# A change to a kernel

A Trainium2 kernel in Tile for eight cores. Each change is traced through the code before it is run; then its result is given, and at the end why.

## The inputs

From the reference program:

~~~python
kernel_name = 'mk_seq_postln_d1_jaxref_r8_615207'
_drawn_inputs = setup_float32
def setup_float32(seed: int=0):
    np.random.seed(seed)
    _w = jnp.asarray
    def _L0_attn_setup():
        import jax, jax.numpy as jnp
        import numpy as np
        from jax import lax
        D_MODEL = 128
        N_HEADS = 8
        D_HEAD = 64
        D_INNER = N_HEADS * D_HEAD
        B, T = (4, 512)
        LN_EPS = 1e-05
        NORM_EPS = 1e-12
        key = jax.random.key(0)
        ks = jax.random.split(key, 6)
        s_proj = (2.0 / (D_MODEL + D_INNER)) ** 0.5
        x = jax.random.normal(ks[0], (B, T, D_MODEL), jnp.float32)
        Wq = jax.random.normal(ks[1], (D_MODEL, D_INNER), jnp.float32) * s_proj
        Wk = jax.random.normal(ks[2], (D_MODEL, D_INNER), jnp.float32) * s_proj
        Wv = jax.random.normal(ks[3], (D_MODEL, D_INNER), jnp.float32) * s_proj
        Wa = jax.random.normal(ks[4], (D_MODEL, D_INNER), jnp.float32) * s_proj
        ba = jnp.full((D_INNER,), 3.0, jnp.float32)
        Wo = jax.random.normal(ks[5], (D_INNER, D_MODEL), jnp.float32) * s_proj
        gamma = jnp.ones((D_MODEL,), jnp.float32)
        beta = jnp.zeros((D_MODEL,), jnp.float32)
        return {'x': x, 'Wq': Wq, 'Wk': Wk, 'Wv': Wv, 'Wa': Wa, 'ba': ba, 'Wo': Wo, 'gamma': gamma, 'beta': beta}
    _L0_attn_in = _L0_attn_setup()
    def _L0_ffn_setup():
        import jax, jax.numpy as jnp
        import numpy as np
        H = 128
        F = 512
        E = 8
        K = 2
        B, S = (2, 128)
        key = jax.random.key(0)
        k0, k1, k2, k3, k4 = jax.random.split(key, 5)
        s = 0.02
        x = jax.random.normal(k0, (B, S, H), dtype=jnp.float32)
        Wr = jax.random.normal(k1, (E, H), dtype=jnp.float32) * s
        W1 = jax.random.normal(k2, (E, H, F), dtype=jnp.float32) * s
        W3 = jax.random.normal(k3, (E, H, F), dtype=jnp.float32) * s
        W2 = jax.random.normal(k4, (E, F, H), dtype=jnp.float32) * s
        return {'x': x, 'Wr': Wr, 'W1': W1, 'W2': W2, 'W3': W3}
    _L0_ffn_in = _L0_ffn_setup()
    _d = {'L0_attn_x': _L0_attn_in['x'], 'L0_attn_Wq': _L0_attn_in['Wq'], 'L0_attn_Wk': _L0_attn_in['Wk'], 'L0_attn_Wv': _L0_attn_in['Wv'], 'L0_attn_Wa': _L0_attn_in['Wa'], 'L0_attn_ba': _L0_attn_in['ba'], 'L0_attn_Wo': _L0_attn_in['Wo'], 'L0_attn_gamma': _L0_attn_in['gamma'], 'L0_attn_beta': _L0_attn_in['beta'], 'L0_ffn_Wr': _L0_ffn_in['Wr'], 'L0_ffn_W1': _L0_ffn_in['W1'], 'L0_ffn_W2': _L0_ffn_in['W2'], 'L0_ffn_W3': _L0_ffn_in['W3']}
    _x0 = _d['L0_attn_x']
    _d['L0_attn_x'] = jax.random.normal(jax.random.fold_in(jax.random.key(0), 1), (16, 256, 128), dtype=_x0.dtype)
    del _x0
    return _d
def setup_float32(seed=0):
    import zlib
    import numpy as np
    out = dict(_drawn_inputs(seed))
    spreads = {'L0_attn_ba': (3.0, 0.2), 'L0_attn_gamma': (1.0, 0.2), 'L0_attn_beta': (0.0, 0.1)}
    factors = {'L0_ffn_Wr': 7.781, 'L0_ffn_W1': 6.858, 'L0_ffn_W2': 6.834, 'L0_ffn_W3': 6.823}
    for name, (base, spread) in spreads.items():
        noise = np.random.default_rng([zlib.crc32(name.encode()), seed]).standard_normal(out[name].shape)
        drawn = base * np.exp(spread * noise) if base else spread * noise
        out[name] = jnp.asarray(drawn.astype(out[name].dtype))
    for name, factor in factors.items():
        out[name] = (out[name] * factor).astype(out[name].dtype)
    return out
def setup_inputs():
    return {k: jnp.asarray(v).astype(jnp.bfloat16) for k, v in setup_float32(0).items()}
~~~

## The kernel

This version passes the check below.

~~~python
import numpy as np
import concourse.bass as bass
import concourse.tile as tile
from concourse import mybir
F32 = mybir.dt.float32
F32R = mybir.dt.float32r
F16 = mybir.dt.float16
BF = mybir.dt.bfloat16
ALU = mybir.AluOpType
ACTF = mybir.ActivationFunctionType
LN2 = 0.6931471805599453
def input_shard_spec():
    return {"L0_attn_x": (("core_a", "core_b", "hbm"), None, None)}
def _consts():
    p = np.arange(128)[:, None]
    f = np.arange(128)[None, :]
    ident = (p == f).astype(np.float32)
    cmask = (f >= p).astype(np.float32)
    m0 = -(p > f).astype(np.float32)
    m1 = (p <= f).astype(np.float32)
    row0 = np.broadcast_to(p == 0, (128, 128)).astype(np.float32)
    hind = np.stack([(p[:, 0] < 64), (p[:, 0] >= 64)], axis=1).astype(np.float32)
    return np.concatenate([ident, row0, m0, m1, cmask, hind], axis=1)
def kernel(tc, ins, outs):
    nc = tc.nc
    out = outs[0]
    x = ins["L0_attn_x"]
    V, S, G, T, Y = nc.vector, nc.scalar, nc.gpsimd, nc.tensor, nc.sync
    c16n = _consts()
    import ml_dtypes
    c16d = nc.inline_tensor(c16n.astype(ml_dtypes.bfloat16))
    with (
        tc.sbuf_pool(name="const", bufs=1) as cp,
        tc.sbuf_pool(name="work", bufs=1) as wp,
        tc.sbuf_pool(name="rot", bufs=3) as rp,
        tc.psum_pool(name="ps", bufs=1) as pp,
    ):
        A0, A1, A2, A3, B0, B1, B2, C0 = ("a0", "a1", "a2", "a3", "b0", "b1", "b2", "c0")
        def bank(tag, shape, name, dt=F32):
            return pp.tile(shape, dt, name=name, tag=tag)
        act_seen = {6: [], 18: []}
        act_load = {}
        def act(tbl, *a, **k):
            r = S.activation(*a, **k)
            if tbl in act_load:
                tc.add_manual_dep(r.ins, act_load[tbl].ins.name,
                                  mybir.DependencyInfo(mybir.DependencyClass.NoSync, mybir.DependencyReason.DATA),
                                  reason="table")
            act_seen.setdefault(tbl, []).append(r)
            return r
        def load_table(tbl, name, after):
            r = S.preload_act_table_set(name)
            for q in act_seen.get(after, []):
                tc.add_manual_dep(r.ins, q.ins.name,
                                  mybir.DependencyInfo(mybir.DependencyClass.NoSync, mybir.DependencyReason.DATA),
                                  reason="table")
            act_load[tbl] = r
        xt = wp.tile([128, 4, 128], BF, name="xt")
        for b in range(2):
            Y.dma_start(out=xt[:, 2 * b:2 * b + 2, :], in_=x[b, :, :].rearrange("(c p) d -> p c d", p=128))
        c16 = cp.tile([128, 642], BF, name="c16")
        S.dma_start(out=c16[:], in_=c16d[:, :])
        load_table(6, "natural_log_exp_and_others", None)
        gb = cp.tile([128, 2], BF, name="gb")
        Y.dma_start(out=gb[:, 0:1], in_=ins["L0_attn_gamma"][:].rearrange("(p o) -> p o", o=1))
        Y.dma_start(out=gb[:, 1:2], in_=ins["L0_attn_beta"][:].rearrange("(p o) -> p o", o=1))
        ba = cp.tile([128, 512], BF, name="ba")
        V.memset(ba[:].bitcast(mybir.dt.uint32), 0)
        Y.dma_start(out=ba[0:1, :], in_=ins["L0_attn_ba"][:].rearrange("(o f) -> o f", o=1))
        wr = cp.tile([8, 128], BF, name="wr")
        Y.dma_start(out=wr[:], in_=ins["L0_ffn_Wr"][:, :])
        wts = {}
        for n in ("Wa", "Wk", "Wv", "Wq"):
            wts[n] = cp.tile([128, 512], F32R, name=n)
            G.dma_start(out=wts[n][:], in_=ins["L0_attn_" + n][:, :])
        wa, wk, wq, wv = (wts[n] for n in ("Wa", "Wk", "Wq", "Wv"))
        wo = cp.tile([128, 4, 128], F32R, name="wo")
        last = G.dma_start(out=wo[:], in_=ins["L0_attn_Wo"][:, :].rearrange("(i p) d -> p i d", p=128))
        w1 = cp.tile([128, 8, 512], BF, name="w1")
        w3 = cp.tile([128, 8, 512], BF, name="w3")
        w2 = cp.tile([128, 8, 4, 128], BF, name="w2")
        with tc.issue_after(last.ins):
            for h in range(2):
                e2 = slice(4 * h, 4 * h + 4)
                G.dma_start(out=w1[:, e2, :], in_=ins["L0_ffn_W1"][e2, :, :].rearrange("e p f -> p e f"))
                G.dma_start(out=w3[:, e2, :], in_=ins["L0_ffn_W3"][e2, :, :].rearrange("e p f -> p e f"))
                G.dma_start(out=w2[:, e2, :, :], in_=ins["L0_ffn_W2"][e2, :, :].rearrange("e (p c) d -> p e c d", c=4))
        identb, row0 = c16[:, 0:128], c16[:, 128:256]
        cmask = c16[:, 512:640]
        hind = c16[:, 640:642]
        idf = cp.tile([128, 128], F32, name="idf")
        V.tensor_copy(idf[:], identb)
        identf = idf[:]
        eps = cp.tile([128, 1], F32, name="eps")
        V.memset(eps[:], 1e-5)
        c8 = cp.tile([128, 1], F32, name="c8")
        V.memset(c8[:], 8.0 * LN2)
        zt = cp.tile([128, 512], BF, name="zt")
        V.memset(zt[:].bitcast(mybir.dt.uint32), 0)
        warm = bank(C0, [128, 512], "warm")
        for _ in range(11):
            T.matmul(warm[:], zt[:, 0:128], zt[:], start=True, stop=True)
        mcum = cp.tile([128, 2, 128], F16, name="mcum")
        V.tensor_copy(mcum[:].rearrange("p a b -> p (a b)"), c16[:, 256:512])
        gbf = cp.tile([128, 2], F32, name="gbf")
        V.tensor_copy(gbf[:], gb[:])
        wrT = cp.tile([128, 8], BF, name="wrT")
        id16 = cp.tile([128, 128], F16, name="id16")
        V.tensor_copy(id16[:], identb)
        def newton_rsqrt(y, var, n):
            v = rp.tile([128, n], F32, name="nv")
            t = rp.tile([128, n], F32, name="nt")
            V.tensor_scalar(v[:], var, 1e-5, None, ALU.add)
            V.tensor_scalar(y[:].bitcast(mybir.dt.int32), v[:].bitcast(mybir.dt.int32), -0.5, 1597463007.0, ALU.mult, ALU.add)
            for _ in range(3):
                V.scalar_tensor_tensor(t[:], y[:], -0.5, y[:], ALU.mult, ALU.mult)
                V.tensor_tensor(t[:], t[:], v[:], ALU.mult)
                V.scalar_tensor_tensor(y[:], t[:], 1.5, y[:], ALU.add, ALU.mult)
        vz = []
        for b in range(2):
            t = wp.tile([128, 2, 4, 4, 64], F32R, name=f"vz{b}")
            (V if b == 0 else G).memset(t[:, :, :, 1:3, :].bitcast(F32), 0.0)
            vz.append(t)
        st_all = {}
        def stats(name, src, n=2):
            st = rp.tile([128, n, 6], F32, name="st")
            mv = rp.tile([128, n, 2], F32, name="mv")
            rs = rp.tile([128, n], F32, name="rs")
            for j in range(n):
                V.bn_stats(st[:, j, :], src[:, j, :])
            for j in range(n):
                V.bn_aggr(mv[:, j, :], st[:, j, :])
            if name == "l0":
                act(6, rs[:], mv[:, :, 1], ACTF.Ln, bias=eps[:])
                act(6, rs[:], rs[:], ACTF.Exp, scale=-0.5)
            else:
                newton_rsqrt(rs, mv[:, :, 1], n)
            return mv, rs
        D = [dict() for _ in range(2)]
        def busy(ap, n=1):
            for _ in range(n):
                T.matmul(ap, zt[:, 0:128], zt[:], start=True, stop=True, skip_group_check=True)
        def ln0(b):
            d = D[b]
            x_b = xt[:, 2 * b:2 * b + 2, :]
            mv, rs = stats("l0", x_b)
            xh = wp.tile([128, 2, 128], F32, name=f"xh{b}")
            for j in range(2):
                V.tensor_scalar(xh[:, j, :], x_b[:, j, :], mv[:, j, 0:1], rs[:, j:j + 1], ALU.subtract, ALU.mult)
            d["xh"] = xh
        def front(b, banks):
            d = D[b]
            nb = [0]
            def nxt(shape, name):
                nb[0] += 1
                return bank(banks[(nb[0] - 1) % len(banks)], shape, name)
            xhT = nxt([128, 2, 128], "xhT")
            for j in range(2):
                T.transpose(xhT[:, j, :], d["xh"][:, j, :], identf)
            xnT = wp.tile([128, 256], F32R, name=f"xnT{b}")
            V.tensor_scalar(xnT[:], xhT[:].rearrange("p a b -> p (a b)"), gbf[:, 0:1], gbf[:, 1:2], ALU.mult, ALU.add)
            yield
            sp = wp.tile([128, 2, 512], F16, name=f"sp{b}")
            for j in range(2):
                zp = nxt([128, 512], "zp")
                T.matmul(zp[:], row0, ba[:], start=True, stop=False)
                T.matmul(zp[:], xnT[:, 128 * j:128 * (j + 1)], wa[:], start=False, stop=True)
                u = rp.tile([128, 512], F32, name="u")
                act(6, u[:], zp[:], ACTF.Exp, scale=-1.0)
                act(6, sp[:, j, :], u[:], ACTF.Ln, bias=1.0)
            yield
            kh = wp.tile([128, 4, 256], F32R, name=f"kh{b}")
            qh = wp.tile([128, 4, 256], F32R, name=f"qh{b}")
            ksqs = []
            for ip in range(2):
                isl = slice(2 * ip, 2 * ip + 2)
                Pp = nxt([128, 2, 256], "Pp")
                if b == 0:
                    busy(Pp[:], 2 if ip == 0 else 1)
                for k in range(2):
                    i = 2 * ip + k
                    for j in range(2):
                        T.matmul(Pp[:, k, 128 * j:128 * (j + 1)], sp[:, j, 128 * i:128 * (i + 1)], mcum[:, j, :], start=True, stop=True)
                em = rp.tile([128, 2, 256], F32, name="em")
                act(6, em[:], Pp[:], ACTF.Exp)
                ep = rp.tile([128, 2, 256], F32, name="ep")
                act(6, ep[:], Pp[:], ACTF.Exp, scale=-1.0)
                yield
                kp = nxt([128, 2, 256], "kp")
                for k in range(2):
                    i = 2 * ip + k
                    T.matmul(kp[:, k, :], wk[:, 128 * i:128 * (i + 1)], xnT[:], start=True, stop=True)
                ksq = rp.tile([128, 2, 256], BF, name="ksq")
                act(6, ksq[:], kp[:], ACTF.Square)
                ksqs.append(ksq)
                V.tensor_tensor(kh[:, isl, :], kp[:], em[:], ALU.mult)
                qp = nxt([128, 2, 256], "qp")
                if b == 0:
                    busy(qp[:], 2)
                for k in range(2):
                    i = 2 * ip + k
                    T.matmul(qp[:, k, :], wq[:, 128 * i:128 * (i + 1)], xnT[:], start=True, stop=True)
                V.tensor_tensor(qh[:, isl, :], qp[:], ep[:], ALU.mult)
                yield
            d.update(kh=kh, qh=qh)
            ss = nxt([128, 2, 8], "ss")
            for ip in range(2):
                for k in range(2):
                    i = 2 * ip + k
                    for j in range(2):
                        T.matmul(ss[:, j, 2 * i:2 * i + 2], ksqs[ip][:, k, 128 * j:128 * (j + 1)], hind, start=True, stop=True)
            rn = wp.tile([128, 2, 8], F32, name=f"rn{b}")
            V.tensor_scalar(rn[:], ss[:], 1e-24, None, ALU.max)
            act(6, rn[:], rn[:], ACTF.Ln, scale=65536.0)
            act(6, rn[:], rn[:], ACTF.Exp, scale=-0.5, bias=c8[:])
            for j in range(2):
                vp = nxt([128, 4, 2, 64], "vp")
                if b == 0:
                    busy(vp[:], 2)
                T.matmul(vp[:].rearrange("p a b c -> p (a b c)"), xnT[:, 128 * j:128 * (j + 1)], wv[:], start=True, stop=True)
                V.tensor_tensor(vz[b][:, j, :, ::3, :], vp[:],
                                rn[:, j, :].rearrange("p (i two o) -> p i two o", two=2, o=1).broadcast_to([128, 4, 2, 64]),
                                ALU.mult)
            yield
        cm = cmask.rearrange("p (o f) -> p o f", o=1).broadcast_to([128, 2, 128])
        def score(b, sbanks, obank, ybank, early):
            d = D[b]
            kh, qh = d["kh"], d["qh"]
            at = wp.tile([128, 4, 2, 3, 128], F32R, name=f"at{b}")
            oT = wp.tile([128, 4, 256], F32R, name=f"oT{b}")
            d["oT"] = oT
            def proj(i):
                for j in range(2):
                    T.matmul(d["yp"][:, j, :], oT[:, i, 128 * j:128 * (j + 1)], wo[:, i, :],
                             start=(i == 0 and j == 0), stop=(i == 3), skip_group_check=True)
            def sc(i):
                sb = sbanks[i % len(sbanks)]
                s = [bank(sb[par], [128, 3, 128], "s") for par in range(2)]
                for par in range(2):
                    rows = slice(64 * par, 64 * par + 64)
                    T.matmul(s[par][:, 0:2, :].rearrange("p a b -> p (a b)"), kh[rows, i, 0:128], qh[rows, i, :], start=True, stop=True)
                for par in range(2):
                    rows = slice(64 * par, 64 * par + 64)
                    T.matmul(s[par][:, 2, :], kh[rows, i, 128:256], qh[rows, i, 128:256], start=True, stop=True)
                for par in range(2):
                    act(None, at[:, i, par, 1, :], s[par][:, 1, :], ACTF.Copy)
                    V.tensor_tensor(at[:, i, par, 0::2, :], s[par][:, 0::2, :], cm, ALU.mult)
            def av(i):
                op = bank(obank, [128, 512], "op")
                busy(op[:], 2)
                op = op[:, 0:256]
                for par in range(2):
                    T.matmul(op, vz[b][:, 0, i, 2 * par:2 * par + 2, :].rearrange("p a b -> p (a b)"),
                             at[:, i, par, 0:2, :].rearrange("p a b -> p (a b)"),
                             start=(par == 0), stop=False, skip_group_check=True)
                for par in range(2):
                    T.matmul(op[:, 128:256], vz[b][:, 1, i, 2 * par:2 * par + 2, :].rearrange("p a b -> p (a b)"), at[:, i, par, 2, :],
                             start=False, stop=True, skip_group_check=True)
                act(None, oT[:, i, :], op, ACTF.Copy)
            sc(0)
            yield
            for i in range(4):
                if i < 3:
                    sc(i + 1)
                    yield
                if i == 3 and early:
                    d["yp"] = bank(ybank, [128, 2, 128], "yp")
                    for q in range(3):
                        proj(q)
                av(i)
                yield
            if early:
                proj(3)
            else:
                d["yp"] = bank(ybank, [128, 2, 128], "yp")
                for q in range(4):
                    proj(q)
            yield
        def post(b, xbank, lbank, wbanks, ybank, ln):
            d = D[b]
            y = wp.tile([128, 2, 128], F32, name=f"y{b}")
            V.scalar_tensor_tensor(y[:], xt[:, 2 * b:2 * b + 2, :], 2.0, d["yp"][:], ALU.mult, ALU.add)
            mv, rs = stats(ln, y)
            if b == 0:
                load_table(18, "silu_and_others", 6)
            x1 = wp.tile([128, 2, 128], F32, name=f"x1{b}")
            for j in range(2):
                V.tensor_scalar(x1[:, j, :], y[:, j, :], mv[:, j, 0:1], rs[:, j:j + 1], ALU.subtract, ALU.mult)
            yield
            xp = bank(xbank, [128, 256], "x1Tp")
            for j in range(2):
                T.transpose(xp[:, 128 * j:128 * (j + 1)], x1[:, j, :], identf)
            xs = xp[:].rearrange("p (q j) -> p j q", j=2)
            xhi = wp.tile([128, 2, 128], BF, name=f"xhi{b}")
            act(None, xhi[:], xs, ACTF.Copy)
            xlo = wp.tile([128, 2, 128], BF, name=f"xlo{b}")
            V.tensor_tensor(xlo[:], xs, xhi[:], ALU.subtract)
            d.update(xhi=xhi, xlo=xlo)
            yield
            lg = bank(lbank, [128, 2, 8], "lg")
            first = True
            for part in (xhi, xlo):
                for j in range(2):
                    T.matmul(lg[:, j, :], part[:, j, :], wrT[:], start=first, stop=part is xlo, skip_group_check=True)
                    first = False
            m8 = wp.tile([128, 2, 8], F32, name=f"m8{b}")
            for j in range(2):
                V.max(m8[:, j, :], lg[:, j, :])
            th = wp.tile([128, 2, 1], F32, name=f"th{b}")
            V.tensor_tensor(th[:], m8[:, :, 0:1], m8[:, :, 1:2], ALU.subtract)
            act(18, th[:], th[:], ACTF.Tanh, scale=0.5)
            g2 = wp.tile([128, 2, 8], F32, name=f"g2{b}")
            V.tensor_tensor(g2[:], lg[:], m8[:, :, 1:2].broadcast_to([128, 2, 8]), ALU.is_ge)
            g1 = wp.tile([128, 2, 8], F32, name=f"g1{b}")
            V.tensor_tensor(g1[:], lg[:], m8[:, :, 0:1].broadcast_to([128, 2, 8]), ALU.is_ge)
            V.tensor_scalar(g2[:], g2[:], 0.5, None, ALU.mult)
            V.tensor_tensor(g1[:], g1[:], g2[:], ALU.subtract)
            ww = wp.tile([128, 2, 8], F16, name=f"ww{b}")
            for j in range(2):
                V.scalar_tensor_tensor(ww[:, j, :], g1[:, j, :], th[:, j, :], g2[:, j, :], ALU.mult, ALU.add)
            yield
            xw = wp.tile([128, 8, 2, 128], BF, name=f"xw{b}")
            d["xw"] = xw
            if b == 0:
                d["pre"] = [moe_h1(b, 0, cpair, (A0, A2)[cpair]) for cpair in range(2)]
            for q in range(4):
                wb = bank(wbanks[q % len(wbanks)], [128, 2, 2, 128], "wb")
                for k in range(2):
                    for j in range(2):
                        T.matmul(wb[:, k, j, :], ww[:, j, 2 * q + k:2 * q + k + 1].broadcast_to([128, 128]), id16[:], start=True, stop=True)
                xb = xhi[:].rearrange("p (o j) q -> p o (j q)", o=1).broadcast_to([128, 2, 256])
                dst = xw[:, 2 * q:2 * q + 2, :, :].rearrange("p e j q -> p e (j q)")
                if q == 0:
                    V.tensor_tensor(dst, wb[:].rearrange("p e j q -> p e (j q)"), xb, ALU.mult)
                else:
                    wsb = rp.tile([128, 2, 256], F16, name="wsb")
                    act(None, wsb[:], wb[:].rearrange("p e j q -> p e (j q)"), ACTF.Copy)
                    G.tensor_tensor(dst, wsb[:], xb, ALU.mult)
                yield
            ya = bank(ybank, [128, 2, 128], "yacc")
            first = True
            for part in (xhi, xlo):
                for j in range(2):
                    T.matmul(ya[:, j, :], part[:, j, :], identb, start=first, stop=False, skip_group_check=True)
                    first = False
            d["ya"] = ya
        def moe_h1(b, e, cpair, tag):
            h1 = bank(tag, [128, 2, 256], "h1")
            for k in range(2):
                T.matmul(h1[:, k, :], w1[:, e, 2 * cpair + k::4], D[b]["xhi"][:].rearrange("p j q -> p (j q)"), start=True, stop=True)
            g = rp.tile([128, 2, 256], BF, name="g")
            act(18, g[:], h1[:], ACTF.Silu)
            return g
        hb = [0]
        def moe(b, e, banks):
            d = D[b]
            xhi, xw, ya = d["xhi"], d["xw"], d["ya"]
            for cpair in range(2):
                g = d["pre"][cpair] if e == 0 and "pre" in d else moe_h1(b, e, cpair, banks[hb[0] % len(banks)])
                h3 = bank(banks[(hb[0] + 1) % len(banks)], [128, 2, 256], "h3")
                hb[0] += 2
                for k in range(2):
                    T.matmul(h3[:, k, :], w3[:, e, 2 * cpair + k::4], xw[:, e, :, :].rearrange("p j q -> p (j q)"), start=True, stop=True)
                hm = rp.tile([128, 2, 256], BF, name="hm")
                V.tensor_tensor(hm[:], h3[:], g[:], ALU.mult)
                for k in range(2):
                    c = 2 * cpair + k
                    for j in range(2):
                        T.matmul(ya[:, j, :], hm[:, k, 128 * j:128 * (j + 1)], w2[:, e, c, :], start=False, stop=(e == 7 and c == 3), skip_group_check=True)
                yield
        every = wp.tile([128, 2, 8, 256], BF, name="every")
        def finish_ln(b):
            d = D[b]
            mv, rs = stats("l0" if b == 1 else "l2", d["ya"])
            mine = wp.tile([128, 256], BF, name=f"mine{b}")
            for j in range(2):
                V.tensor_scalar(mine[:, 128 * j:128 * (j + 1)], d["ya"][:, j, :], mv[:, j, 0:1], rs[:, j:j + 1], ALU.subtract, ALU.mult)
            d.update(mine=mine)
        def run(*gens):
            gens = list(gens)
            while gens:
                for g in list(gens):
                    if next(g, StopIteration) is StopIteration:
                        gens.remove(g)
        def seq(*fs):
            for f in fs:
                yield from f()
        ln0(0)
        ln0(1)
        wrT_ps = bank(B0, [128, 8], "wrT_ps", BF)
        T.transpose(wrT_ps[:], wr[:], c16[0:8, 0:8])
        V.tensor_copy(wrT[:], wrT_ps[:])
        run(front(0, [A0, A1, A2, A3, C0]))
        ab = [A0, A1, A2, A3]
        run(seq(lambda: score(0, [(A0, A1), (A2, A3)], C0, A0, True),
                lambda: post(0, A1, A2, [A1, A3], C0, "l0"),
                *[(lambda e=e: moe(0, e, ab)) for e in range(8)]),
            seq(lambda: front(1, [B0, B1, B2]),
                lambda: score(1, [(B0, B1)], B2, B0, False),
                lambda: post(1, B1, B2, [B0, B1], B2, "l1")))
        finish_ln(0)
        for e in range(8):
            run(moe(1, e, [A0, A1, A2, A3, B0, B1]))
        act_load.clear()
        load_table(6, "natural_log_exp_and_others", 18)
        finish_ln(1)
        for b in range(2):
            ev = every[:, b, :, :]
            with tc.collective(replica_groups=[list(range(8))], shared_outs=[ev], sems=1) as cc:
                (recv,) = cc.sems
                cc.remote_dma_broadcast_einops(ev, D[b]["mine"][:], remote_sem=recv, repeat="R p f -> S p R f")
                cc.wait_inc(recv, 16, acquire=[ev])
            Y.dma_start(out=out[:, :, :].rearrange("(r b) (p j) d -> b p r (j d)", b=2, j=2)[b], in_=ev)
~~~

## The check

Each version is built for the chip and then run in the instruction-level simulator with its race detector on. The run must end, and the outputs must be finite and agree with the reference within bounds. A version can fail by a data race, a semaphore race, a deadlock, NaN or inf, wrong values, a read of memory that it has not written, or a refusal by the build. The simulator fills memory that was never written with NaN and refuses most reads of bytes that still belong to an earlier tile. Tile gives a tile its slot at its first write; tiles of one tag take their slots in the order in which the code first writes them, while other ready work may be reordered; a deadlock over slots is found when the kernel is built.

## Change 1, to the kernel above

~~~diff
--- before.py
+++ after.py
@@ -38,6 +38,10 @@
         A0, A1, A2, A3, B0, B1, B2, C0 = ("a0", "a1", "a2", "a3", "b0", "b1", "b2", "c0")
         def bank(tag, shape, name, dt=F32):
             return pp.tile(shape, dt, name=name, tag=tag)
+        def after(r, q):
+            tc.add_manual_dep(r.ins, q.ins.name,
+                              mybir.DependencyInfo(mybir.DependencyClass.NoSync, mybir.DependencyReason.DATA),
+                              reason="order")
         act_seen = {6: [], 18: []}
         act_load = {}
         def act(tbl, *a, **k):
@@ -107,7 +111,7 @@
         wrT = cp.tile([128, 8], BF, name="wrT")
         id16 = cp.tile([128, 128], F16, name="id16")
         V.tensor_copy(id16[:], identb)
-        def newton_rsqrt(y, var, n):
+        def newton_rsqrt(y, var, n, V):
             v = rp.tile([128, n], F32, name="nv")
             t = rp.tile([128, n], F32, name="nt")
             V.tensor_scalar(v[:], var, 1e-5, None, ALU.add)
@@ -134,12 +138,14 @@
                 act(6, rs[:], mv[:, :, 1], ACTF.Ln, bias=eps[:])
                 act(6, rs[:], rs[:], ACTF.Exp, scale=-0.5)
             else:
-                newton_rsqrt(rs, mv[:, :, 1], n)
+                newton_rsqrt(rs, mv[:, :, 1], n, G)
             return mv, rs
         D = [dict() for _ in range(2)]
-        def busy(ap, n=1):
+        def busy(ap, n=1, behind=None):
             for _ in range(n):
-                T.matmul(ap, zt[:, 0:128], zt[:], start=True, stop=True, skip_group_check=True)
+                r = T.matmul(ap, zt[:, 0:128], zt[:], start=True, stop=True, skip_group_check=True)
+                if behind is not None:
+                    after(r, behind)
         def ln0(b):
             d = D[b]
             x_b = xt[:, 2 * b:2 * b + 2, :]
@@ -158,13 +164,14 @@
             for j in range(2):
                 T.transpose(xhT[:, j, :], d["xh"][:, j, :], identf)
             xnT = wp.tile([128, 256], F32R, name=f"xnT{b}")
-            V.tensor_scalar(xnT[:], xhT[:].rearrange("p a b -> p (a b)"), gbf[:, 0:1], gbf[:, 1:2], ALU.mult, ALU.add)
+            for j in range(2):
+                V.tensor_scalar(xnT[:, 128 * j:128 * (j + 1)], xhT[:, j, :], gbf[:, 0:1], gbf[:, 1:2], ALU.mult, ALU.add)
             yield
             sp = wp.tile([128, 2, 512], F16, name=f"sp{b}")
             for j in range(2):
                 zp = nxt([128, 512], "zp")
                 T.matmul(zp[:], row0, ba[:], start=True, stop=False)
-                T.matmul(zp[:], xnT[:, 128 * j:128 * (j + 1)], wa[:], start=False, stop=True)
+                zmm = T.matmul(zp[:], xnT[:, 128 * j:128 * (j + 1)], wa[:], start=False, stop=True)
                 u = rp.tile([128, 512], F32, name="u")
                 act(6, u[:], zp[:], ACTF.Exp, scale=-1.0)
                 act(6, sp[:, j, :], u[:], ACTF.Ln, bias=1.0)
@@ -176,7 +183,7 @@
                 isl = slice(2 * ip, 2 * ip + 2)
                 Pp = nxt([128, 2, 256], "Pp")
                 if b == 0:
-                    busy(Pp[:], 2 if ip == 0 else 1)
+                    busy(Pp[:], 2 if ip == 0 else 1, zmm)
                 for k in range(2):
                     i = 2 * ip + k
                     for j in range(2):
@@ -184,19 +191,19 @@
                 em = rp.tile([128, 2, 256], F32, name="em")
                 act(6, em[:], Pp[:], ACTF.Exp)
                 ep = rp.tile([128, 2, 256], F32, name="ep")
-                act(6, ep[:], Pp[:], ACTF.Exp, scale=-1.0)
+                epi = act(6, ep[:], Pp[:], ACTF.Exp, scale=-1.0)
                 yield
                 kp = nxt([128, 2, 256], "kp")
                 for k in range(2):
                     i = 2 * ip + k
                     T.matmul(kp[:, k, :], wk[:, 128 * i:128 * (i + 1)], xnT[:], start=True, stop=True)
                 ksq = rp.tile([128, 2, 256], BF, name="ksq")
-                act(6, ksq[:], kp[:], ACTF.Square)
+                after(act(6, ksq[:], kp[:], ACTF.Square), epi)
                 ksqs.append(ksq)
                 V.tensor_tensor(kh[:, isl, :], kp[:], em[:], ALU.mult)
                 qp = nxt([128, 2, 256], "qp")
                 if b == 0:
-                    busy(qp[:], 2)
+                    busy(qp[:], 2, zmm)
                 for k in range(2):
                     i = 2 * ip + k
                     T.matmul(qp[:, k, :], wq[:, 128 * i:128 * (i + 1)], xnT[:], start=True, stop=True)
@@ -216,7 +223,7 @@
             for j in range(2):
                 vp = nxt([128, 4, 2, 64], "vp")
                 if b == 0:
-                    busy(vp[:], 2)
+                    busy(vp[:], 2, zmm)
                 T.matmul(vp[:].rearrange("p a b c -> p (a b c)"), xnT[:, 128 * j:128 * (j + 1)], wv[:], start=True, stop=True)
                 V.tensor_tensor(vz[b][:, j, :, ::3, :], vp[:],
                                 rn[:, j, :].rearrange("p (i two o) -> p i two o", two=2, o=1).broadcast_to([128, 4, 2, 64]),
@@ -247,7 +254,7 @@
                     V.tensor_tensor(at[:, i, par, 0::2, :], s[par][:, 0::2, :], cm, ALU.mult)
             def av(i):
                 op = bank(obank, [128, 512], "op")
-                busy(op[:], 2)
+                busy(op[:], 2 if b == 0 else 1)
                 op = op[:, 0:256]
                 for par in range(2):
                     T.matmul(op, vz[b][:, 0, i, 2 * par:2 * par + 2, :].rearrange("p a b -> p (a b)"),
@@ -303,6 +310,13 @@
                 for j in range(2):
                     T.matmul(lg[:, j, :], part[:, j, :], wrT[:], start=first, stop=part is xlo, skip_group_check=True)
                     first = False
+            ya = bank(ybank, [128, 2, 128], "yacc")
+            first = True
+            for part in (xhi, xlo):
+                for j in range(2):
+                    T.matmul(ya[:, j, :], part[:, j, :], identb, start=first, stop=False, skip_group_check=True)
+                    first = False
+            d["ya"] = ya
             m8 = wp.tile([128, 2, 8], F32, name=f"m8{b}")
             for j in range(2):
                 V.max(m8[:, j, :], lg[:, j, :])
@@ -319,31 +333,26 @@
             for j in range(2):
                 V.scalar_tensor_tensor(ww[:, j, :], g1[:, j, :], th[:, j, :], g2[:, j, :], ALU.mult, ALU.add)
             yield
-            xw = wp.tile([128, 8, 2, 128], BF, name=f"xw{b}")
-            d["xw"] = xw
+            d["ww"] = ww
+            d["xw"] = wp.tile([128, 8, 2, 128], BF, name=f"xw{b}")
             if b == 0:
                 d["pre"] = [moe_h1(b, 0, cpair, (A0, A2)[cpair]) for cpair in range(2)]
-            for q in range(4):
-                wb = bank(wbanks[q % len(wbanks)], [128, 2, 2, 128], "wb")
-                for k in range(2):
-                    for j in range(2):
-                        T.matmul(wb[:, k, j, :], ww[:, j, 2 * q + k:2 * q + k + 1].broadcast_to([128, 128]), id16[:], start=True, stop=True)
-                xb = xhi[:].rearrange("p (o j) q -> p o (j q)", o=1).broadcast_to([128, 2, 256])
-                dst = xw[:, 2 * q:2 * q + 2, :, :].rearrange("p e j q -> p e (j q)")
-                if q == 0:
-                    V.tensor_tensor(dst, wb[:].rearrange("p e j q -> p e (j q)"), xb, ALU.mult)
-                else:
-                    wsb = rp.tile([128, 2, 256], F16, name="wsb")
-                    act(None, wsb[:], wb[:].rearrange("p e j q -> p e (j q)"), ACTF.Copy)
-                    G.tensor_tensor(dst, wsb[:], xb, ALU.mult)
-                yield
-            ya = bank(ybank, [128, 2, 128], "yacc")
-            first = True
-            for part in (xhi, xlo):
+            scaled(b, 0, wbanks[0])
+        def scaled(b, q, tag):
+            d = D[b]
+            ww, xhi, xw = d["ww"], d["xhi"], d["xw"]
+            wb = bank(tag, [128, 2, 2, 128], "wb")
+            for k in range(2):
                 for j in range(2):
-                    T.matmul(ya[:, j, :], part[:, j, :], identb, start=first, stop=False, skip_group_check=True)
-                    first = False
-            d["ya"] = ya
+                    T.matmul(wb[:, k, j, :], ww[:, j, 2 * q + k:2 * q + k + 1].broadcast_to([128, 128]), id16[:], start=True, stop=True)
+            xb = xhi[:].rearrange("p (o j) q -> p o (j q)", o=1).broadcast_to([128, 2, 256])
+            dst = xw[:, 2 * q:2 * q + 2, :, :].rearrange("p e j q -> p e (j q)")
+            if q == 0:
+                V.tensor_tensor(dst, wb[:].rearrange("p e j q -> p e (j q)"), xb, ALU.mult)
+            else:
+                wsb = rp.tile([128, 2, 256], F16, name="wsb")
+                act(None, wsb[:], wb[:].rearrange("p e j q -> p e (j q)"), ACTF.Copy)
+                G.tensor_tensor(dst, wsb[:], xb, ALU.mult)
         def moe_h1(b, e, cpair, tag):
             h1 = bank(tag, [128, 2, 256], "h1")
             for k in range(2):
@@ -354,7 +363,10 @@
         hb = [0]
         def moe(b, e, banks):
             d = D[b]
-            xhi, xw, ya = d["xhi"], d["xw"], d["ya"]
+            xw, ya = d["xw"], d["ya"]
+            if e % 2 == 0 and e < 6:
+                scaled(b, e // 2 + 1, banks[hb[0] % len(banks)])
+                hb[0] += 1
             for cpair in range(2):
                 g = d["pre"][cpair] if e == 0 and "pre" in d else moe_h1(b, e, cpair, banks[hb[0] % len(banks)])
                 h3 = bank(banks[(hb[0] + 1) % len(banks)], [128, 2, 256], "h3")
@@ -393,11 +405,11 @@
         run(front(0, [A0, A1, A2, A3, C0]))
         ab = [A0, A1, A2, A3]
         run(seq(lambda: score(0, [(A0, A1), (A2, A3)], C0, A0, True),
-                lambda: post(0, A1, A2, [A1, A3], C0, "l0"),
+                lambda: post(0, A1, A2, [A1], C0, "l0"),
                 *[(lambda e=e: moe(0, e, ab)) for e in range(8)]),
             seq(lambda: front(1, [B0, B1, B2]),
                 lambda: score(1, [(B0, B1)], B2, B0, False),
-                lambda: post(1, B1, B2, [B0, B1], B2, "l1")))
+                lambda: post(1, B1, B0, [B1], B2, "l1")))
         finish_ln(0)
         for e in range(8):
             run(moe(1, e, [A0, A1, A2, A3, B0, B1]))
~~~

### Trace

1. Hunks in order.
 - A new helper `after(r, q)` adds a NoSync edge from r to q.
 - `newton_rsqrt` takes its engine as parameter `V`, and `stats` passes `G`.
 - `busy` gains `behind`.
 - The `xnT` write is split over j, in 128-column halves.
 - `zmm` and `epi` are kept. Three `busy` calls go behind `zmm`, and the Square goes behind `epi`.
 - `av` issues one filler matmul for b=1.
 - `yacc` moves up, straight after the `lg` matmuls.
 - The q loop becomes `scaled(b, q, tag)`: q=0 in `post`, q=1..3 in `moe` at e=0, 2, 4, taking a bank from `banks[hb[0] % len(banks)]`.
 - `post(0)` gets wbanks `[A1]`. `post(1)` gets lbank B0 and wbanks `[B1]`.

2. Names. Does the function `after` collide with `def load_table(tbl, name, after)`? Inside that function the parameter hides the helper and is used only in `act_seen.get(after, [])`, so the two do not meet. `scaled` and `moe_h1` are defined after `post`, but the generator bodies first run at `run(...)`, when both names are bound. `post` still contains yields, so it remains a generator when `scaled(b, 0, wbanks[0])` is its last statement.

3. NoSync edges. `zmm` ends as the j=1 matmul on `zp`. The fillers on `Pp`, `qp` and `vp` come later in the code, on the same engine. `epi` precedes the Square in the same iteration, also on one engine. Every edge points to an earlier instruction. Could slots close a cycle? For front(0) the rotation over A0,A1,A2,A3,C0 gives xhT A0, zp A1, zp A2, Pp A3, kp C0, qp A0, Pp A1, kp A2, qp A3, ss C0, vp A0, vp A1. `zmm` needs A2, xnT and wa, none of which waits on a filler. There is no cycle, and data waits on `sp` and `xnT` remain Tile's.

4. `xnT` halves. `xhT[:, j, :]` is [128,128] and the destination `xnT[:, 128 * j:128 * (j + 1)]` is [128,128]. VectorE may now read half 0 while TensorE transposes half 1 in the same bank. Is that a PSUM collision? Both accesses are to one tile, and Tile serializes any same-bank pair of two engines within a tensor, so the half read and the second transpose are ordered. Together the halves cover columns 0..255, which the kp and qp matmuls read.

5. `newton_rsqrt` on GpSimd. The Trainium skill's PSUM page says GpSimd cannot access PSUM. The operands are `mv[:, :, 1]`, `rs`, `v` and `t`, all `rp` tiles in SBUF, even when the source of `bn_stats` is `d["ya"]` in PSUM: `bn_stats` and `bn_aggr` in `stats` still use the outer V. The calls are `tensor_scalar`, `scalar_tensor_tensor` and `tensor_tensor`, elementwise over n=2. All operands cover partitions 0..127, so each core reads only what it wrote itself, and the V→G→V handover of mv and rs is through tracked tiles.

6. Does the arithmetic survive? The int32 step is `-0.5 * bits + 1597463007.0`. The skill says the ordinary elementwise path on GpSimd computes in fp32, so the seed is rounded by at most some tens of units in the integer, which three Newton steps remove. Whether the builder takes `scalar_tensor_tensor` on GpSimd the Trainium skill does not say; this stays a residual risk, not a finding.

7. `av` with one filler for b=1. The filler and the first real matmul both have start=True (`start=(par == 0)`), and only `op[:, 0:256]` is read. The filler count alters no value.

8. Early `yacc`, b=0. Bank C0 held the `op` of av(3), whose last reader is the Copy to `oT[:, 3, :]`; proj(3) and hence yp depend on it, long before `yacc`. After that no tile takes C0: front(1) and score(1) use B banks, moe(0) uses A0..A3. `lg` is in A2, so the start of `yacc` cannot clear the bits of `lg`. Within `yacc`, only the first matmul has start=True; its clear covers the bank, so `ya[:, 1, :]` finds clear bits and overwrites, then xlo and later experts add.

9. Early `yacc`, b=1. With lbank B2 as before, `lg` and `yacc` would need one slot while `lg` is still to be read. The call now passes B0: `post(1, B1, B0, [B1], B2, "l1")`. B0 held `yp`, read only by the first line of `post`, so `lg` follows its release. B2 held `op`, released by the oT Copy. moe(1) uses A0..A3,B0,B1, so B2 stays with `yacc` until finish_ln(1).

10. `post(0)` banks: yp A0, xp A1, lg A2. The pre h1 tiles take A0 and A2; their predecessors are read by y, and by max, is_ge and is_ge, all earlier in code. wb takes A1 after xhi and xlo have read xp. Each release depends only on earlier instructions.

11. First trips of moe(0), hb=0. At e=0, scaled q=1 is in A0 (pre h1 released by its Silu) and hb becomes 1. cpair 0: h3 in `banks[2]`=A2, hb=3. cpair 1: h3 in `banks[4 % 4]`=A0 after the Copy of wb, hb=5. At e=1: h1 A1, h3 A2, then h1 A3, h3 A0, hb=9. At e=2: scaled q=2 in A1, hb=10, then h1 A2 and h3 A3. Where a cpair makes an h1, its h1 and h3 are adjacent in the rotation, hence distinct. The end is 32+3=35. moe(1) starts at 35 mod 6 = 5: wb in B1, where wb q=0 was read by V; then h1 A0, h3 A1.

12. Is every `xw` row written before it is read? q covers experts 2q and 2q+1. q=0 in post serves e=0,1; q=1 at e=0 serves 2,3; q=2 at e=2 serves 4,5; q=3 at e=4 serves 6,7. `e % 2 == 0 and e < 6` gives exactly 0, 2, 4. `d["ww"]` and `d["xw"]` are set in post before any moe of that b. G reads `wsb` and `xhi` in SBUF, not wb.

13. Rotating tiles. g has 3 slots; the two pre tiles hold two until their hm at e=0, during which no other g is made, as post(1) has no pre and moe(1) starts after `run`. wsb is used once per two experts. No slot waits on a later write.

14. Activation tables. Yields in front and score are unchanged: front(1) takes 7 and score(0) takes 9, so all table-6 calls of front(1) are traced before `load_table(18, ...)` in post(0). post(1) uses "l1" and finish_ln(0) uses "l2", the Newton path; only Copies without a table fall between. finish_ln(1) follows the reload.

15. Weighing. No certain fault was met. The riskiest new access is `yacc` in B2 while `lg` of b=1 is live, closed by the new lbank B0 in the `post(1, ...)` call; next comes the spread `scaled`, closed by the q-to-e count. The remaining doubt is the builder's acceptance of the GpSimd operations. The forecast is a pass.

Verdict before the run: it passes the check (chance of passing: 85 in 100).

### Result

The version was refused by the build.

~~~text
ValueError: I-681: Engine Pool is invalid for TensorScalarPtr instruction. Must be DVE. A scalar_tensor_tensor runs only on the Vector engine (DVE), and the compiler refuses the program. Use nc.vector.scalar_tensor_tensor
~~~

## Trying a fix

The message refuses a `scalar_tensor_tensor` placed on Pool: its TensorScalarPtr form runs only on DVE. The change gave `newton_rsqrt` a parameter `V`, and the call `newton_rsqrt(rs, mv[:, :, 1], n, G)` in `stats` makes every operation of the body a GpSimd one. Each of three rounds issues two `scalar_tensor_tensor`, so one call issues six forbidden instructions. Step 6 left this as a doubt, not a finding. The `scalar_tensor_tensor` lines of `post`, for `y` and `ww`, use the outer `nc.vector` and are legal. A repair has to give `y*(1.5 - 0.5*v*y*y)` in operations that GpSimd takes. Passing the vector engine again would undo the move. `tensor_tensor` and a `tensor_scalar` with two immediates, -0.5 and 1.5, give the same formula and keep the work on `G`.

~~~diff
--- before.py
+++ after.py
@@ -118,7 +118,8 @@
             V.tensor_scalar(y[:].bitcast(mybir.dt.int32), v[:].bitcast(mybir.dt.int32), -0.5, 1597463007.0, ALU.mult, ALU.add)
             for _ in range(3):
-                V.scalar_tensor_tensor(t[:], y[:], -0.5, y[:], ALU.mult, ALU.mult)
+                V.tensor_tensor(t[:], y[:], y[:], ALU.mult)
                 V.tensor_tensor(t[:], t[:], v[:], ALU.mult)
-                V.scalar_tensor_tensor(y[:], t[:], 1.5, y[:], ALU.add, ALU.mult)
+                V.tensor_scalar(t[:], t[:], -0.5, 1.5, ALU.mult, ALU.add)
+                V.tensor_tensor(y[:], t[:], y[:], ALU.mult)
         vz = []
         for b in range(2):
~~~

No `scalar_tensor_tensor` is left on `G`; each round now has four operations in place of two fused ones and one plain one, on the same SBUF tiles, so no space is added. Only rounding in the last bits differs. The int32 seed by `tensor_scalar` on GpSimd stays the main risk, since the refusal may have hidden a second one or a different conversion. The new bank order has also not been run. A pass is likely. Chance of passing: 84 in 100.

The patched version passed the check.

The run confirms that the build and the check accept `tensor_tensor` and `tensor_scalar`, the int32 seed included, on GpSimd here; the patched version was not run on a chip. The patch cures the fault for the check and adds no ordering edge. It gives up the fused form, with four operations a round instead of three. The sentence "Only rounding in the last bits differs" is too strong: multiplying by -0.5 is exact in fp32 short of underflow, so with each step rounded to fp32 the two forms give the same values. No run tested the change's other hunks alone. No other printed line issues `scalar_tensor_tensor` on `G`.

## Why change 1 failed

The deciding rule, an operation kind tied to one engine, comes from the build's message: legality goes by instruction and engine, not by memory, partitions or arithmetic alone. Before the change the name `V` inside `newton_rsqrt` was the outer `nc.vector`, so both fused lines were legal. The changed path is taken for "l1" in `post(1, ...)` and "l2" in `finish_ln(0)`; "l0" never enters it.

On a chip. The build refuses this version, so no program exists and nothing reaches a chip.

The trace in hindsight. Step 6 met the exact place and left it as "a residual risk, not a finding"; the verdict then weighed an open question as a probable pass. Step 5 had already called the operations "elementwise over n=2", which checked memory and partitions, not the instruction kind.

The printed diff showed that a helper written for `nc.vector` was redirected whole to `nc.gpsimd`. Four of its five written calls (two `tensor_scalar`, two `scalar_tensor_tensor`) are of kinds that the kernel issues nowhere else on `G`; `G.tensor_tensor` alone had a passing precedent.

Step 14 says that only Copies without a table fall between; in fact the Tanh and Silu calls there use table 18. Its conclusion stands.

To carry over. When a helper is handed another engine, check every instruction in its body for that engine by opcode, not only operands and memory: `scalar_tensor_tensor` is refused on Pool, while the patched version's `tensor_tensor` and `tensor_scalar` passed there.
